# A change to a kernel

A Trainium2 kernel in raw Bass. Each change is traced through the code before it is run; then its result is given, and at the end why.

## The inputs

From the reference program:

~~~python
kernel_name = 'mk_xattn_ffn_d2_seqx_r4_5a370c'
~~~

The reference program's inputs, by name, type and shape:

~~~text
x: float32 [32, 128, 256]
ctx_1024: float32 [32, 128, 256]
mask_BxS_bk1: bool [32, 128]
L0_ffn_w12: float32 [8, 1024, 256]
L0_ffn_w3: float32 [8, 256, 512]
L0_ffn_gate_w: float32 [8, 256]
L1_ffn_w1: float32 [1024, 256]
L1_ffn_b1: float32 [1024]
L1_ffn_w2: float32 [256, 1024]
L1_ffn_b2: float32 [256]
~~~

## The kernel

This version passes the check below. Parts that the changes do not touch are left out, as marked.

~~~python
from contextlib import ExitStack
from functools import partial
from itertools import islice
import concourse.bass as bass
from concourse import mybir
ALU = mybir.AluOpType
ACT = mybir.ActivationFunctionType
DT = mybir.dt
F32, F32R, F16, BF16 = DT.float32, DT.float32r, DT.float16, DT.bfloat16
I32, U32, U8 = DT.int32, DT.uint32, DT.uint8
AX_X = mybir.AxisListType.X
P = 128
T = 32
D = 256
DC = D // P
# ... lines 16 to 19 left out
FC = F // P
Q = 4
NQ = T // Q
R = 2 * Q
NR = T // R
NB = 2 * T + E - 1
# ... lines 26 to 40 left out
READ = 8
# ... lines 42 to 46 left out
ROUND = 1.5 * 2.0 ** 23
LOW_MID = 0x4600
ROUND_LOW = ROUND + LOW_MID
# ... lines 50 to 53 left out
def after(eng, sem, count):
    if not (isinstance(count, int) and count <= 0):
        eng.wait_ge(sem, count)
# ... lines 57 to 113 left out
def build(nc, x, turned, c_rows, c_turned, mask, w12, w3, gate, w1, b1, w2, b2, out):
# ... lines 115 to 118 left out
    with whole:
# ... lines 120 to 123 left out
        PS = whole.enter_context(nc.psum_tensor("banks", [P, 8, 512], F32))
# ... lines 125 to 170 left out
def layer0(nc, beside, sem, sbm, PS, X1, ident, ident16, rowmask, zp, W12, W3, blk_slot, blk_row,
# ... lines 172 to 185 left out
    def block_values(eng, table, j, most):
        _, found = nc.values_load_multi_w_load_instructions(
            table[0:1, j:min(j + READ, NB)], engines=(eng,), min_val=0, max_val=most,
            skip_runtime_bounds_check_because="sums of counts that are at most the number of rows or experts")
        return found
    st = ExitStack()
    with st:
        def sb(name, shape, dt=F32):
            return st.enter_context(nc.sbuf_tensor(name, shape, dt))
# ... lines 195 to 206 left out
        ones = sb("ones", [P, P])
# ... lines 208 to 235 left out
        tot = sb("total", [P, 2, E])
# ... lines 237 to 244 left out
        both = sb("both", [P, T, E], F16)
# ... lines 246 to 252 left out
        w_in = [sem(f"w_of_expert_in{e}") for e in range(E)]
# ... lines 254 to 290 left out
        for b, (x0, x1, z0, z1) in enumerate(batches):
# ... lines 292 to 312 left out
        route_of = {t: r for r, (t0, t1) in enumerate(ROUTES) for t in range(t0, t1)}
# ... lines 314 to 355 left out
        def sync(sp):
# ... lines 357 to 364 left out
            def load_w12(e):
                sp.dma_start(raw(0, slice(e, e + 1)), w12[:, e, :]).then_inc(w_in[e], 16)
            def load_w3(e):
                sp.dma_start(raw(1, slice(e, e + 1)), w3[:, e, :, :].rearrange("p c d -> p (c d)")).then_inc(w_in[e], 16)
# ... lines 369 to 436 left out
        def gpsimd(pool):
            pool.memset(ones[:, :], 1.0).then_inc(ones_made, 1)
            pool.memset(ident[:, :], 0.0).then_inc(ones_made, 1)
            pool.wait_ge(ones_made, 2)
            pool.affine_select(out=tri[:, :], in_=ones[:, :], compare_op=ALU.is_ge, fill=0.0,
# ... lines 442 to 446 left out
            pool.tensor_copy(ones16[:, :], ones[:, :]).then_inc(made, 1)
            pool.affine_select(out=lower16[:, :], in_=ones[:, :], compare_op=ALU.is_gt, fill=0.0,
# ... lines 449 to 520 left out
        def scalar(act):
            a = nc.scalar
            def square(e, n, count):
                after(act, squared, count - 1)
                act.wait_ge(w_in[e], 32)
                at = slice(e, e + 1)
                a.activation(junk[:, count % 2, :], raw(0, at)[:, n * 2 * H:(n + 1) * 2 * H] if n < 2 else raw(1, at), ACT.Square, accum_out=ss[:, 3 * e + n:3 * e + n + 1]).then_inc(squared, 1)
            def high_w(k, kind):
                after(act, w_low, NLOW * k - (3, 0)[kind] if k else 0)
                a.activation(part(kind, to[k], 0), raw(kind, own_slot[k]), ACT.Copy,
                             scale=by_rank[:, 7 + kind, k:k + 1]).then_inc(w_high, 1)
            def high_part(k, n):
                kind, c0, c1 = HIGHS[n]
                after(act, w_low, NLOW * k - (3, 0)[kind])
                a.activation(part(kind, to[k], 0)[:, c0:c1], raw(kind, own_slot[k])[:, c0:c1], ACT.Copy,
                             scale=by_rank[:, 7 + kind, k:k + 1]).then_inc(w_high, 1)
            def make_y(t):
# ... lines 538 to 540 left out
                a.activation(y[:, t % Q, 0:D], x_row(t), ACT.Identity, scale=nsc[:, c:c + 1],
                             bias=nbi[:, c:c + 1]).then_inc(y_made, 1)
            def make_z(t):
# ... lines 544 to 546 left out
                a.activation(z[:, t % 2, :], x_row(t), ACT.Identity, scale=nsc[:, c:c + 1],
                             bias=nbi[:, c:c + 1]).then_inc(z_made, 1)
# ... lines 549 to 556 left out
            def silu(j, u):
                after(act, g_made, j)
                act.wait_ge(h1_made, j + 1)
                a.activation(s[:, :], up_bank(j, 0), ACT.Silu, scale=blk_scale[:, 0, j:j + 1])\
# ... lines 561 to 565 left out
            def keep_y(j, u):
# ... lines 567 to 573 left out
                a.activation(X1[:, kept_at(j), :], PS[:, 6 + u, 0:D], ACT.Copy, scale=weight[:, j:j + 1]).then_inc(ye_made, 1)
# ... lines 575 to 620 left out
        def tensor(pe):
# ... lines 622 to 629 left out
            def gate_x(t):
# ... lines 631 to 633 left out
                for u in range(2):
                    for c in range(DC):
                        mm = pe.matmul(PS[:, 4 + n % 2, u * E:(u + 1) * E],
                                       cT[:, (t + u) % (2 * Q), (DC + c) * P:(DC + c + 1) * P], gT[:, c, :],
                                       start=(c == 0), stop=(c == DC - 1))
                mm.then_inc(xg_made, 1)
# ... lines 640 to 647 left out
            def rank(r):
# ... lines 649 to 655 left out
                for t in range(t0, t1):
                    mm = pe.matmul(bank[:, (t + 1 - t0) * E:], ones16[:, :],
                                   both[:, t:t + 1, :].broadcast_to([P, t1 - t, E]),
                                   start=False, stop=(t == t1 - 1), skip_group_check=True)
                mm.then_inc(ranked, 1)
            def total():
                pe.wait_ge(squared, 3 * E)
                pe.matmul(PS[:, 6, 0:3 * E], ones[:, :], ss[:, :], start=True, stop=True).then_inc(totalled, 1)
            def spread_out(again):
                n = NB - NB1 if again else NB1
                pe.wait_ge(tables, SPREAD2 if again else SPREAD1)
                pe.matmul(PS[:, SPARE_BANK if again else 6, 0:6 * n], ones[0:n, :], spread_of(again)[0:n, :, :].rearrange("p c j -> p (c j)"),
# ... lines 668 to 674 left out
            def up(j, u):
                for half, done in ((0, h1_made), (1, h2_made)):
                    for hc in range(HC):
                        at = half * H + hc * P
                        n = 0
                        for c in range(DC):
                            for zpart, wp in ((0, 0), (1, 0), (0, 1)):
                                k = zpart * DC + c
                                mm = pe.matmul(up_bank(j, half)[:, hc * P:(hc + 1) * P],
# ... lines 684 to 686 left out
                    mm.then_inc(done, 1)
            def down(j, u, e):
# ... lines 689 to 691 left out
                for c in range(HC):
                    for gg, wp in ((gh, 1), (gh, 0), (gl, 0)):
                        mm = pe.matmul(PS[:, 6 + u, 0:D], gg[:, u, c * P:(c + 1) * P],
# ... lines 695 to 699 left out
                mm.then_inc(yo_made, 1)
            pe.wait_ge(made, MADE)
            pe.wait_ge(gm_in, 32)
            for c in range(DC):
                mm = pe.matmul(PS[:, 7, 0:E], ones[:, :], gT[:, c, :], start=(c == 0), stop=(c == DC - 1))
            mm.then_inc(g_summed, 1)
            pe.wait_ge(set_up, SET_UP)
            for s0 in range(T + 1):
# ... lines 708 to 715 left out
                if s0 == TOTAL_STEP:
                    total()
# ... lines 718 to 748 left out
        def vector(dve):
# ... lines 750 to 839 left out
            def scale():
                ch = Chain(dve, scaled, 0)
                dve.wait_ge(totalled, 1)
                sums = PS[:, 6, 0:3 * E].rearrange("p (e three) -> p e three", three=3)
                ch.post(v.tensor_reduce(tot[:, 0, :], sums[:, :, 0:2], AX_X, ALU.add))
                ch.post(v.tensor_copy(tot[:, 1, :], sums[:, :, 2]))
# ... lines 846 to 890 left out
            def choose(r):
# ... lines 892 to 894 left out
                tt = slice(t0, t1)
# ... lines 896 to 899 left out
                def pick(logits, top, code, one_hot):
                    ch.join()
                    ch.post(v.tensor_reduce(top[:, tt], logits, AX_X, ALU.max))
# ... lines 903 to 910 left out
                    ch.post(v.tensor_reduce(code[:, tt], a1[:, 0:n, :], AX_X, ALU.max))
# ... lines 912 to 926 left out
            def put_down(r):
# ... lines 928 to 930 left out
                tt = slice(t0, t1)
# ... lines 932 to 939 left out
                for k, hot_k in enumerate((first, second)):
# ... lines 941 to 944 left out
                    ch.post(v.tensor_reduce(pos[:, tt, k], a4[:, 0:n, :], AX_X, ALU.add))
# ... lines 946 to 950 left out
            def put_told(r):
                dve.wait_ge(exped, r + 1)
                for p0, p1 in pieces[r]:
                    slots = slice(p0 % ZP, p0 % ZP + p1 - p0)
# ... lines 955 to 961 left out
            def block_tables():
# ... lines 963 to 986 left out
                ch.post(v.tensor_reduce(nblk, over, AX_X, ALU.add))
# ... lines 988 to 997 left out
                ch.post(v.tensor_reduce(bend, square, AX_X, ALU.add))
# ... lines 999 to 1009 left out
                ch.post(v.tensor_reduce(by_rank[:, 2:9, 0:E].rearrange("p c k -> p k c"), every, AX_X, ALU.add))
# ... lines 1011 to 1014 left out
                ch.post(v.tensor_tensor_scan(bend, ones[:, 0:E], blocks, 0.0, ALU.mult, ALU.add))
# ... lines 1016 to 1026 left out
                ch.post(v.tensor_reduce(found, hot[:, 0:E], AX_X, ALU.add))
# ... lines 1028 to 1038 left out
                ch.post(v.tensor_reduce(own[:, :], hots, AX_X, ALU.add))
# ... lines 1040 to 1050 left out
                keep_tables(ch, PS[:, 6, 0:6 * n], slice(0, NB1))
                assert ch.n == TABLE1, ch.n
            def keep_tables(ch, bank, cols):
                wide = bank.rearrange("p (c j) -> p c j", c=6)
                ch.post(v.tensor_copy(blk_row[:, cols], wide[:, 0, :]))
                ch.post(v.tensor_copy(blk_slot[:, cols], wide[:, 1, :]))
                ch.post(v.tensor_scalar(blk_code[:, cols], wide[:, 2, :], -1.0, float(E), ALU.mult, ALU.add))
                ch.post(v.tensor_copy(blk_scale[:, :, cols], wide[:, 3:6, :]))
            def late_tables():
# ... lines 1060 to 1079 left out
                for k in range(2):
# ... lines 1081 to 1085 left out
                    ch.post(v.tensor_reduce(ended[:, k, :], over[:, k, :, :], AX_X, ALU.add))
                    yield
                for k in range(2):
# ... lines 1089 to 1093 left out
                    ch.post(v.tensor_reduce(ends_of[:, 1 + k, :], ranks[:, k, :, :], AX_X, ALU.add))
# ... lines 1095 to 1099 left out
                ch.post(v.tensor_tensor_scan(bend, ones[:, 0:K], length, 0.0, ALU.mult, ALU.add))
# ... lines 1101 to 1109 left out
                ch.post(v.tensor_reduce(found, hot[:, 0:K], AX_X, ALU.add))
# ... lines 1111 to 1120 left out
                ch.post(v.tensor_reduce(led, moved_on, AX_X, ALU.add))
# ... lines 1122 to 1125 left out
                ch.post(v.tensor_reduce(own[:, :], hots, AX_X, ALU.add))
# ... lines 1127 to 1137 left out
                keep_tables(ch, PS[:, SPARE_BANK, 0:6 * n], slice(NB1, NB))
# ... lines 1139 to 1160 left out
            def weigh(b):
                cols = slice(READ * b, min(READ * b + READ, NB))
                n = cols.stop - cols.start
                ch = Chain(dve, weighed, WEIGH * b)
                dve.wait_ge(told_got, 16 * cols.stop)
                ch.post(v.tensor_tensor(hit[:, 0:n], told_in[:, cols, 1], blk_code[:, cols], ALU.is_equal))
                ch.link(v.tensor_scalar(share[:, 0:n], told_in[:, cols, 2], 1.0, None, ALU.add))
                ch.post(v.scalar_tensor_tensor(out=aim[:, 0:n], in0=hit[:, 0:n], scalar=-float(T * P),
                                               in1=told_in[:, cols, 0], op0=ALU.mult, op1=ALU.add))
                ch.post(v.reciprocal(share[:, 0:n], share[:, 0:n]))
                ch.link(v.tensor_tensor(hit[:, 0:n], hit[:, 0:n], told_in[:, cols, 2], ALU.max))
                ch.post(v.tensor_tensor(dest[:, cols], aim[:, 0:n], spill[:, cols], ALU.max))
                ch.link(v.tensor_tensor(share[:, 0:n], share[:, 0:n], blk_scale[:, 2, cols], ALU.mult))
                ch.link(v.tensor_tensor(weight[:, cols], hit[:, 0:n], share[:, 0:n], ALU.mult))
# ... lines 1175 to 1177 left out
            for b, (x0, x1, z0, z1) in enumerate(batches):
# ... lines 1179 to 1200 left out
            for s0 in range(T + 1):
# ... lines 1202 to 1205 left out
                if s0 - 1 == TOTAL_STEP:
                    scale_links = scale()
# ... lines 1208 to 1218 left out
                for t in range(*x_stat_step.get(s0, (0, 0))):
# ... lines 1220 to 1227 left out
                for t in z_tiles.get(s0 - 1, ()):
# ... lines 1229 to 1235 left out
                if s0 in low_step:
                    links()
                    for piece in low_step[s0]:
                        low_w(*piece)
                for _ in range(NORM):
                    links()
                if s0 == TABLE_STEP + 2:
                    advance(table, 1)
                if s0 - 2 in route_end:
                    scale_gaps(route_end.index(s0 - 2))
                if s0 - 3 in route_end:
                    put_told(route_end.index(s0 - 3))
            dve.wait_ge(tables, TABLE1)
            e = list(block_values(mybir.EngineType.DVE, blk_slot, 0, E))
            hold(0, 0)
            x1_moments(T - 1)
            hold(1, 1)
            for piece in ((0, 4), (1, 0), (1, 1)):
                low_w(*piece)
            choice_links = choose(LAST)
            put_links = table_links = iter(())
            def more(j):
                if j < RANK_AT:
                    advance(choice_links, 1)
                elif PUT_AT <= j < TABLE_AT:
                    advance(put_links, 1)
                elif TABLE_AT < j:
                    advance(table_links, 1)
            hidden(0, 0)
            hold(2, 0)
            rest_g(0, 0)
            weigh(0)
            for j in range(NB):
                u = j % 2
                if j == RANK_AT:
                    advance(choice_links, PICK)
                    scale_gaps(LAST)
                if j == PUT_AT:
                    put_links = put_down(LAST)
                if j == TABLE_AT:
                    advance(put_links, PUT)
                    put_told(LAST)
                    tell_tails()
                    table = late_tables()
                    table_links = islice(table, SECOND_LINKS)
                if j == SPREAD_AT:
                    advance(table_links, SECOND_LINKS)
                if j == SPREAD_AT + 2:
                    advance(table, 1)
                if j + 3 < NB:
                    hold(j + 3, 1 - u)
                    if j < SPREAD_AT:
                        more(j)
                if j + 1 < NB:
                    hidden(j + 1, 1 - u)
                    if j < SPREAD_AT:
                        more(j)
                for piece in low_at.get(j, ()):
                    low_w(*piece)
                if j + 1 < NB:
                    rest_g(j + 1, 1 - u)
                    if j < SPREAD_AT:
                        more(j)
                if (j + 2) % READ == 0 and j + 2 < NB:
                    weigh((j + 2) // READ)
                if SUMS_AT <= j < SUMS_AT + EARLY:
                    beside["sum"](dve, j - SUMS_AT)
# ... lines 1303 to 1308 stand in the diff
            return st.enter_context(nc.sbuf_tensor(name, shape, dt))
        w1q = sb("w1_ternary", [P, DC, F], F16)
        w2q = sb("w2_ternary", [P, FC, D], F16)
        wmean = sb("w_means", [P, 2])
        wmore = sb("w_means_by_step", [P, 2])
        magic = sb("magic", [P, 3])
        b3 = sb("b1_parts", [P, F], F32R)
        b2b = sb("b2_rows", [P, D])
        st3 = sb("x3_moments", [P, T, 6])
        low_sel = sb("mid_shares", [P, 2], F16)
        one16 = sb("ones16_ffn", [P, P], F16)
        w2mid = sb("w2_mid_parts", [P, D], F16)
        b1c = sb("b1_in", [P, F // P])
        bhl = sb("b1_high_low", [P, 2, F // P], F32R)
        cs = zp[:, :, :].rearrange("p z d -> p (z d)")[:, 0:R * D].bitcast(F32).rearrange("p (t d) -> p t d", t=R)
        small_home = zp[:, :, :].rearrange("p z d -> p (z d)")[:, R * D + Q * D:].bitcast(F32)
        early_rows = [late_tile[:, 0:Q * D].rearrange("p (t d) -> p t d", t=Q),
                      zp[:, :, :].rearrange("p z d -> p (z d)")[:, R * D:R * D + Q * D].bitcast(F32)
                      .rearrange("p (t d) -> p t d", t=Q)]
# ... lines 1328 to 1334 stand in the diff
        qs = sb("q_neg", [P, R, D])
        ne = sb("neg_scores", [P, Q, P])
        least = sb("neg_max", [P, Q])
        pr = sb("exps", [P, Q, P])
        pT = sb("exps_T", [P, 2, P])
        total = sb("exp_sums", [P, Q])
        inv = sb("exp_invs", [P, Q])
        stt = small_home[:, 0:6 * T].rearrange("p (t s) -> p t s", s=6)
        var, rst, gap = (small_home[:, n:n + R] for n in range(6 * T, 6 * T + 3 * R, R))
        small = small_home[:, 7 * T:7 * T + 2 * R].rearrange("p (k n) -> p k n", k=2)
        qsc, qbi = small_home[:, 8 * T:9 * T], small_home[:, 9 * T:10 * T]
        b_in, b1_moved = sem("b_in"), sem("b1_moved")
        b3_made = sem("b1_parts")
        r_in = [sem(f"rows_in{k}") for k in range(RB // Q)]
        w_in = [sem("w1_in"), sem("w2_in")]
        w_summed, w_total, scales_made, magic_made, w_round, w_sign = (sem("w_" + n) for n in (
            "summed", "totalled", "scales", "magic", "rounded", "ternary"))
        x2_own, x2_stat, norms_made, q_made = (sem("a1_" + n) for n in ("x2", "x2_stat", "norms", "q"))
        qt_made, qt_kept, sc_made, ne_made, p_made = (sem("a1_" + n) for n in (
            "q_turned", "q_turned_kept", "scores", "neg_scores", "exps"))
        pt_made, pt_kept, inv_made, o_made, x3_made, x3_stat = (sem("a1_" + n) for n in (
            "pt_made", "pt_kept", "inverse", "out", "x3", "x3_stat"))
        LINKS = VARIANCE_N + RSQRT_N + 3
        NORM_N = VARIANCE_N + RSQRT_N
        def normed(b):
            return LINKS * (b + 1)
        NORMS = ((0, R), (R, EARLY), (EARLY, EARLY + Q), (EARLY + Q, EARLY + R), (EARLY + R, T))
        norm_of = [[t0 <= t < t1 for t0, t1 in NORMS].index(True) for t in range(T)]
        taken_at = {t - EARLY + Q: [t] for t in range(EARLY, T)}
        summed = list(range(EARLY)) + [t for s in range(T) for t in taken_at.get(s, ())]
        sums_done = {t: i + 1 for i, t in enumerate(summed)}
        d = sb("x_centred", [P, R, D])
        xb = sb("x_plus_b2", [P, R, D])
        t1 = sb("x_rounded", [P, Q, D])
        x1T = sb("x_steps_T", [P, 2, DC * P], F16)
        h = sb("hidden_ffn", [P, R, F])
        junk = sb("squares", [P, F], BF16)
        t2 = sb("h_rounded", [P, Q, F])
        hT = sb("h_steps_T", [P, 2, FC * P], F16)
        fin = sb("rows_out", [P, Q, D])
        fmean, fvar, frst, ftmp, fgap = (sb("ffn_" + n, [P, T]) for n in ("mean", "var", "rst", "tmp", "gap"))
        am, al, be, am2, k1, k2, ss = (sb("ffn_" + n, [P, R]) for n in (
            "amax", "alpha", "beta", "amax2", "k1", "k2", "squares"))
        a1, ar, ial, a2, r2, v2, tm2, ah, g2 = (sb("ffn_" + n, [P, Q]) for n in (
            "clip", "scaled", "alpha_inv", "clip2", "rst2", "var2", "tmp2", "scaled2", "gap2"))
        ial3 = sb("ffn_alpha_inv_parts", [P, Q, 3], F32R)
        ialT = sb("ffn_alpha_inv_T", [P, 2, Q * P], F32R)
        w_mid, w2_mid = sem("w_mid_sums"), sem("w2_mid_parts")
        fnorms, d_made, xb_made, am_made, t1_made, links1 = (sem("f_" + n) for n in (
            "norms", "centred", "x_b2", "amax", "x_rounded", "links1"))
        xt_made, xt_kept, h_made, gelu_made, sq_made, am2_made = (sem("f_" + n) for n in (
            "xt_made", "xt_kept", "h_psum", "gelu", "squares", "amax2"))
        links2, t2_made, ht_made, ht_kept, y_made, fin_made = (sem("f_" + n) for n in (
            "links2", "h_rounded", "ht_made", "ht_kept", "y_psum", "final"))
        o_out = [sem(f"out_stored{k}") for k in range(Q)]
        bt_made, bt_kept, r2_made = sem("f_alpha_turned"), sem("f_alpha_kept"), sem("f_h_rsqrt")
        RS = 12
        HB = tuple((t, t + Q) for t in range(0, T - Q, Q)) + ((T - Q, T - Q // 2), (T - Q // 2, T))
        h_batch = [[t0 <= t < t1 for t0, t1 in HB].index(True) for t in range(T)]
        h_ended = {t1: n for n, (t0, t1) in enumerate(HB)}
        NORMED = tuple((t, t + R) for t in range(0, T, R))
        L1, L2 = 7, 4
        LATE = 9
        XT, BT, YS, SC = 7, 6, (5, 0), (2, 6)
        def low_half(a):
            return a.bitcast(F16).rearrange("p (d two) -> p d two", two=2)[:, :, 0]
        def at(i, k):
# ... lines 1402 to 1449 left out
        def make_q(act, i, k):
# ... lines 1451 to 1453 left out
            nc.scalar.activation(qs[:, k, :], x_row(i, k), ACT.Identity, scale=qsc[:, t:t + 1],
                                 bias=qbi[:, t:t + 1]).then_inc(q_made, 1)
# ... lines 1456 to 1459 left out
        if True:
            def sync(sp):
# ... lines 1462 to 1473 left out
                def load_w(n, part):
                    cols = slice(part * 512, (part + 1) * 512)
                    sp.dma_start(wst[:, n, cols], (w1, w2)[n].rearrange("p c w -> p (c w)")[:, cols]).then_inc(w_in[n], 16)
# ... lines 1477 to 1491 left out
                for t in range(R, T, 2):
# ... lines 1493 to 1496 left out
                    if t == 2 * R:
                        sp.wait_ge(b1_moved, 32)
                        sp.wait_ge(magic_made, 9)
# ... lines 1500 to 1507 left out
            def gpsimd(pool):
                norms(pool, 1)
                pool.memset(ones[:, :], 1.0).then_inc(magic_made, 1)
                pool.memset(magic[:, 0:1], ROUND).then_inc(magic_made, 1)
                pool.memset(magic[:, 1:2], -ROUND).then_inc(magic_made, 1)
                pool.memset(one16[:, :], 1.0).then_inc(magic_made, 1)
                for n, value in enumerate((-4.0, -2.0)):
                    pool.memset(low_sel[:, n:n + 1], value).then_inc(magic_made, 1)
                pool.memset(magic[:, 2:3], -LOW_OFFSET).then_inc(magic_made, 1)
                pool.memset(b3[:, :].bitcast(F32), 0.0).then_inc(magic_made, 1)
                pool.memset(ialT[:, :, :].bitcast(F32), 0.0).then_inc(magic_made, 1)
# ... lines 1519 to 1529 left out
                def add_b2(t):
                    after(pool, fin_made, t - (R - 1))
                    pool.wait_ge(x3_made, T)
                    pool.wait_ge(b_in, 16)
                    pool.tensor_tensor(xb[:, t % R, :], X1[:, t, :], b2b[:, :], ALU.add).then_inc(xb_made, 1)
                def ffn_norms(n):
                    t0, t1 = NORMED[n]
                    cols = slice(t0, t1)
                    pool.wait_ge(x3_stat, t1)
                    ch = Chain(pool, fnorms, NORM_N * n)
                    vr, y, u = (a[:, cols] for a in (fvar, frst, ftmp))
                    yield from variance(pool, ch, st3[:, cols, :], fmean[:, cols], u, vr, 1.0 + RMS_EPS,
                                        LN_EPS * RMS_EPS)
                    yield from rsqrt_small(pool, ch, y, vr, u, fgap[:, cols])
                    assert ch.n == NORM_N
                for b in range(2, len(NORMS)):
                    norms(pool, b)
                advance(ffn_norms(0), NORM_N)
                for t in range(R):
                    centre(t)
                advance(ffn_norms(1), NORM_N)
                advance(ffn_norms(2), NORM_N)
                for t in range(3):
                    round_x(t)
                    centre(t + R)
                last_norms = ffn_norms(3)
                def rsqrt_h(b):
                    t0, t1 = HB[b]
                    cols = slice(t0 % R, t0 % R + t1 - t0)
                    ch = Chain(pool, r2_made, RS * b)
                    y, w, u, g = (a[:, t0 % Q:t0 % Q + t1 - t0] for a in (r2, v2, tm2, g2))
                    after(pool, links2, L2 * min(b, T // Q - 1))
                    pool.wait_ge(sq_made, t1)
                    ch.link(pool.tensor_scalar(w, ss[:, cols], 1.0 / F, RMS_EPS, ALU.mult, ALU.add))
                    yield
                    yield from rsqrt_small(pool, ch, y, w, u, g)
                    assert ch.n == RS
                links = iter(())
                for s in range(T + Q):
                    if s + 3 < T:
                        round_x(s + 3)
                    advance(links, 3)
                    if s + R + 3 < T:
                        centre(s + R + 3)
                    advance(links, 3)
                    if s >= Q:
                        add_b2(s - Q)
                    advance(last_norms, 3)
                    if s in h_ended:
                        advance(links, RS)
                        links = rsqrt_h(h_ended[s])
                    advance(links, 3 if s < T - Q else RS)
            def scalar(act):
                a = nc.scalar
                def keep_turned(i, k):
                    after(act, sc_made, R * i + (k - 1))
                    act.wait_ge(qt_made, R * i + (k + 1))
                    a.activation(qT[:, k % 2, :], PS[:, k % 2, 0:D], ACT.Copy).then_inc(qt_kept, 1)
                def exps(i, k):
                    after(act, pt_made, R * i + (k - 3))
                    after(act, inv_made, R * i + (k - 3))
                    act.wait_ge(ne_made, R * i + (k + 1))
                    a.activation(pr[:, k % Q, :], ne[:, k % Q, :], ACT.Exp, scale=-1.0,
                                 bias=least[:, k % Q:k % Q + 1], accum_out=total[:, k % Q:k % Q + 1]).then_inc(p_made, 1)
                def keep_pt(i, k):
                    after(act, o_made, R * i + (k - 1))
                    act.wait_ge(pt_made, R * i + (k + 1))
# ... lines 1597 to 1623 stand in the diff
                    act.wait_ge(magic_made, 9)
                    after(act, h_made, Q * (b - 1))
                    act.wait_ge(bt_made, b + 1)
                    a.activation(ialT[0:3, b % 2, :], PS[0:3, BT, :], ACT.Copy).then_inc(bt_kept, 1)
                def gelu(t):
                    after(act, t2_made, t - (R - 1))
                    act.wait_ge(h_made, t + 1)
                    a.activation(h[:, t % R, :], PS[:, 1:3, :].rearrange("p a b -> p (a b)"), ACT.Gelu,
                                 scale=al[:, t % R:t % R + 1]).then_inc(gelu_made, 1)
                def square(t):
                    if t % Q == 0:
                        after(act, r2_made, RS * (t // Q - 2) + 1)
                    after(act, sq_made, t)
                    act.wait_ge(gelu_made, t + 1)
                    a.activation(junk[:, :], h[:, t % R, :], ACT.Square, accum_out=ss[:, t % R:t % R + 1]).then_inc(sq_made, 1)
                def keep_ht(t):
                    after(act, y_made, t - 1)
                    act.wait_ge(ht_made, t + 1)
                    a.activation(hT[:, t % 2, :], PS[:, 3 + t % 2, :].bitcast(F16), ACT.Copy).then_inc(ht_kept, 1)
                keep_b(0)
                for s in range(T + LATE):
                    if 1 <= s <= T:
                        square(s - 1)
                    if s < T:
                        gelu(s)
                    if s % Q == 2 and s + 2 < T:
                        keep_b(s // Q + 1)
                    if 0 <= s - 6 < T:
                        keep_ht(s - 6)
            def tensor(pe):
                def turn(i, k):
                    after(pe, qt_kept, R * i + (k - 1))
                    pe.wait_ge(q_made, R * i + (k + 1))
                    for c in range(DC):
                        mm = pe.transpose(PS[:, k % 2, c * P:(c + 1) * P], qs[:, k, c * P:(c + 1) * P], ident[:, :])
                    mm.then_inc(qt_made, 1)
                def scores(i, k):
                    after(pe, ne_made, R * i + (k - 1))
                    pe.wait_ge(qt_kept, R * i + (k + 1))
                    if i == 0 and k == 1:
                        pe.wait_ge(handed_on, NB)
                    pe.wait_ge(c_in[k // 2], 32 * i + (32 + c_before[k // 2]))
                    for c in range(DC):
                        mm = pe.matmul(PS[:, SC[k % 2], 0:P], qT[:, k % 2, c * P:(c + 1) * P],
                                       cTs[:, k, c * P:(c + 1) * P], start=(c == 0), stop=(c == DC - 1))
                    mm.then_inc(sc_made, 1)
                def turn_p(i, k):
                    after(pe, pt_kept, R * i + k)
                    for _ in range(3):
                        pe.matmul(PS[:, 3, P:4 * P], ident16[:, :], ident16[:, :].unsqueeze(1).broadcast_to([P, 3, P]),
                                  start=True, stop=True)
                    pe.wait_ge(p_made, R * i + (k + 1))
                    pe.transpose(PS[:, 3, 0:P], pr[:, k % Q, :], ident[:, :]).then_inc(pt_made, 1)
                def product(i, k):
                    after(pe, x3_made, R * i + (k - 1))
                    pe.wait_ge(pt_kept, R * i + (k + 1))
                    pe.matmul(PS[:, 4 + k % 2, 0:D], pT[:, k % 2, :],
                              cs[:, k, :], start=True, stop=True)\
                        .then_inc(o_made, 1)
                def group(i):
                    for k in range(R):
                        at_tile(turn, i, k, 0)
# ... lines 1686 to 1699 stand in the diff
                    mm.then_inc(w_mid, 1)
                for i in range(NR):
                    group(i)
                mid_sums()
                group(NR)
                def turn_x(t):
                    after(pe, xt_kept, t)
                    pe.wait_ge(t1_made, t + 1)
                    for c in range(DC):
                        mm = pe.transpose(PS[:, XT, 0:P].bitcast(F16)[:, c * P:(c + 1) * P],
                                          low_half(t1[:, t % Q, c * P:(c + 1) * P]), ident16[:, :])
                    mm.then_inc(xt_made, 1)
                def turn_b(b):
                    pe.wait_ge(links1, L1 * (b + 1))
                    after(pe, bt_kept, b)
                    for n in range(Q):
                        mm = pe.transpose(PS[0:3, BT, n * P:(n + 1) * P], ial3[:, n, :].bitcast(F32), ident[:, :])
                    mm.then_inc(bt_made, 1)
                def up(t):
                    if t % Q == 0:
                        pe.wait_ge(bt_kept, t // Q + 1)
                    after(pe, gelu_made, t)
                    pe.wait_ge(xt_kept, t + 1)
                    for c in range(DC):
                        for half in range(2):
                            pe.matmul(PS[:, 1 + half, :], x1T[:, t % 2, c * P:(c + 1) * P],
                                      w1q[:, c, half * 512:(half + 1) * 512], start=(c == 0), stop=False)
                    for half in range(2):
                        mm = pe.matmul(PS[:, 1 + half, :], ialT[:, t // Q % 2, (t % Q) * P:(t % Q + 1) * P],
                                       b3[:, half * 512:(half + 1) * 512], start=False, stop=True)
                    mm.then_inc(h_made, 1)
                def turn_h(t):
                    if t == 0:
                        pe.wait_ge(pt_kept, T)
                        pe.wait_ge(x3_made, T)
                    after(pe, ht_kept, t - 1)
                    pe.wait_ge(t2_made, t + 1)
                    for c in range(FC):
                        mm = pe.transpose(PS[:, 3 + t % 2, :].bitcast(F16)[:, c * P:(c + 1) * P],
                                          low_half(t2[:, t % Q, c * P:(c + 1) * P]), ident16[:, :])
                    mm.then_inc(ht_made, 1)
                def down(t):
                    after(pe, fin_made, t - 1)
                    pe.wait_ge(ht_kept, t + 1)
                    bank = PS[:, YS[t % 2], 0:D]
                    pe.matmul(bank, one16[0:2, :], w2mid[0:2, :], start=True, stop=False)
                    for c in range(FC):
                        mm = pe.matmul(bank, hT[:, t % 2, c * P:(c + 1) * P], w2q[:, c, :], start=False, stop=(c == FC - 1))
                    mm.then_inc(y_made, 1)
                pe.wait_ge(w2_mid, 1)
                pe.wait_ge(ne_made, T)
                turn_b(0)
                turn_x(0)
                pe.wait_ge(b1_moved, 64)
                pe.wait_ge(qt_kept, T)
                for s in range(T + LATE):
                    if s + 1 < T:
                        turn_x(s + 1)
                    if s < T:
                        up(s)
                    if s % Q == 1 and s + 3 < T:
                        turn_b(s // Q + 1)
                    if 0 <= s - 7 < T:
                        down(s - 7)
                    if 0 <= s - 5 < T:
                        turn_h(s - 5)
            def vector(dve):
                v = nc.vector
                def masked(i, k):
                    after(dve, p_made, R * i + (k - 3))
                    dve.wait_ge(sc_made, R * i + (k + 1))
                    v.tensor_scalar(ne[:, k % Q, :], PS[:, SC[k % 2], 0:P], rowmask[:, at(i, k)], HUGE, ALU.add, ALU.min,
                                    accum_out=least[:, k % Q:k % Q + 1]).then_inc(ne_made, 1)
                def invert(i, k):
                    after(dve, x3_made, R * i + (k - 3))
                    dve.wait_ge(p_made, R * i + (k + 1))
                    v.reciprocal(inv[:, k % Q:k % Q + 1], total[:, k % Q:k % Q + 1]).then_inc(inv_made, 1)
                def add_out(i, k):
                    dve.wait_ge(o_made, R * i + (k + 1))
                    dve.wait_ge(inv_made, R * i + (k + 1))
                    v.scalar_tensor_tensor(out=x_row(i, k), in0=PS[:, 4 + k % 2, 0:D], scalar=inv[:, k % Q:k % Q + 1],
                                           in1=x_row(i, k), op0=ALU.mult, op1=ALU.add).then_inc(x3_made, 1)
                def moments_x3(i, k):
                    apart(dve, x3_made, R * i + (k + 1))
                    v.bn_stats(st3[:, at(i, k), :].rearrange("p a s -> p (a s)"), x_row(i, k)).then_inc(x3_stat, 1)
                def group(i):
                    for k in range(R):
                        s = R * i + k
                        at_tile(masked, i, k, 1)
                        for t in taken_at.get(s, ()):
                            sum_own(dve, t)
                        at_tile(add_out, i, k, 5)
                        at_tile(invert, i, k, 3)
                        at_tile(moments_x3, i, k, 6)
                        for t in taken_at.get(s, ()):
# ... lines 1795 to 1803 stand in the diff
                        if T - Q <= s < T + Q:
# ... lines 1805 to 1810 stand in the diff
                    dve.wait_ge(b3_made, 1)
                    v.tensor_tensor(bhl[:, 1, :], b1c[:, :], bhl[:, 0, :].bitcast(F32), ALU.subtract).then_inc(b3_made, 1)
                def mean_of(n):
                    dve.wait_ge(w_total, n + 1)
                    v.tensor_scalar(wmean[:, n:n + 1], PS[:, 7, n:n + 1], 1.0 / (D * F), QUANT_EPS, ALU.mult, ALU.max)\
                        .then_inc(scales_made, 1)
                    dve.wait_ge(scales_made, 2 * n + 1)
                    v.reciprocal(rec[:, n:n + 1], wmean[:, n:n + 1]).then_inc(scales_made, 1)
                def largest_x(t):
                    dve.wait_ge(d_made, t + 1)
                    v.tensor_reduce(am[:, t % R:t % R + 1], d[:, t % R, :], AX_X, ALU.max, apply_absolute_value=True)\
                        .then_inc(am_made, 1)
                def scale_x(b):
                    c0 = b % 2 * Q
                    cols = slice(c0, c0 + Q)
                    if b == 0:
                        dve.wait_ge(scales_made, 5)
                    dve.wait_ge(am_made, Q * b + Q)
                    dve.wait_ge(fnorms, NORM_N * (Q * b // R + 1))
                    after(dve, t1_made, Q * (b - 1))
                    after(dve, gelu_made, Q * (b - 1))
                    after(dve, bt_made, b)
                    ch = Chain(dve, links1, L1 * b)
                    ch.post(v.tensor_scalar(a1[:, :], am[:, cols], QUANT_EPS * (RMS_EPS * LN_EPS) ** 0.5, 1.0 / 127.0,
                                            ALU.max, ALU.mult))
                    ch.post(v.tensor_tensor(ar[:, :], am[:, cols], frst[:, Q * b:Q * b + Q], ALU.mult))
                    yield
                    ch.join()
                    ch.post(v.reciprocal(k1[:, cols], a1[:, :]))
                    ch.post(v.tensor_scalar(al[:, cols], ar[:, :], QUANT_EPS, wmore[:, 0:1], ALU.max, ALU.mult))
                    yield
                    ch.join()
                    ch.post(v.reciprocal(ial[:, :], al[:, cols]))
                    yield
                    ch.join()
                    ch.post(v.tensor_copy(ial3[:, :, 0:2], ial[:, :].unsqueeze(2).broadcast_to([P, Q, 2])))
                    yield
                    ch.join()
                    ch.post(v.tensor_tensor(ial3[:, :, 2], ial[:, :], ial3[:, :, 0].bitcast(F32), ALU.subtract))
                    assert ch.n == L1
                def keep_xt(t):
                    after(dve, h_made, t - 1)
                    dve.wait_ge(xt_made, t + 1)
                    v.tensor_scalar(x1T[:, t % 2, :], PS[:, XT, 0:P].bitcast(F16), -LOW_OFFSET, None, ALU.add).then_inc(xt_kept, 1)
                def largest_h(t):
                    dve.wait_ge(gelu_made, t + 1)
                    v.tensor_reduce(am2[:, t % R:t % R + 1], h[:, t % R, :], AX_X, ALU.max, apply_absolute_value=True)\
                        .then_inc(am2_made, 1)
                def scale_h(b):
                    t0, t1 = HB[b]
                    cols = slice(t0 % R, t0 % R + t1 - t0)
                    own = slice(t0 % Q, t0 % Q + t1 - t0)
                    ch = Chain(dve, links2, L2 * b)
                    dve.wait_ge(am2_made, t1)
                    ch.post(v.tensor_scalar(a2[:, own], am2[:, cols], QUANT_EPS * RMS_EPS ** 0.5, 1.0 / 127.0, ALU.max, ALU.mult))
                    yield
                    ch.join()
                    ch.post(v.reciprocal(k2[:, cols], a2[:, own]))
                    yield
                    dve.wait_ge(r2_made, RS * (b + 1))
                    ch.join()
                    ch.post(v.tensor_tensor(ah[:, own], am2[:, cols], r2[:, own], ALU.mult))
                    yield
                    ch.join()
                    ch.post(v.tensor_scalar(be[:, cols], ah[:, own], QUANT_EPS, wmore[:, 1:2], ALU.max, ALU.mult))
                    assert ch.n == L2
                def round_h(t):
                    after(dve, ht_made, t - (Q - 1))
# ... lines 1879 to 1963 left out
~~~

## The check

Each version is built for the chip and then run in the instruction-level simulator with its race detector on. The run must end, and the outputs must be finite and agree with the reference within bounds. A version can fail by a data race, a semaphore race, a deadlock, NaN or inf, wrong values, a read of memory that it has not written, or a refusal by the build. The simulator fills memory that was never written with NaN and refuses most reads of bytes that still belong to an earlier tile.

## Change 1, to the kernel above

~~~diff
--- before.py
+++ after.py
@@ -1303,6 +1303,11 @@
     return sync, gpsimd, scalar, tensor, vector, all_handed, rows_in, w_in, [32] * R, work, win_made, ye_made
 RB = 2 * R
 def layer1(nc, beside, sem, PS, X1, ident, ident16, rowmask, zp, token_rows, cd, ctd, b1, b1_rows, b2, w1, w2, od, steps_done, x_in, c_in, c_before, late_tile, held, handed_on):
+    W_PARTS, MAGIC = 4, 7
+    quarters = [(n, q) for n in range(2) for q in range(W_PARTS)]
+    size_at = {16 + m: quarters[2 * m:2 * m + 2] for m in range(W_PARTS)}
+    round_at = {20 + m: quarters[2 * m:2 * m + 2] for m in range(W_PARTS)}
+    sign_at = {21 + m: [nq] for m, nq in enumerate(quarters)}
     st = ExitStack()
     with st:
         def sb(name, shape, dt=F32):
@@ -1328,7 +1333,7 @@
         cTs = sb("c1_T_in", [P, R, DC * P])
         ones = sb("ones_ffn", [P, P])
         wst = sb("w_ffn_in", [P, 2, DC * F])
-        sums = sb("abs_sums", [P, 2])
+        sums = sb("abs_sums", [P, 2, W_PARTS])
         rec = sb("w_scales", [P, 2])
         rows = sb("expert_rows_in", [P, RB, D])
         qT = sb("q_T", [P, 2, D])
@@ -1597,27 +1602,19 @@
                     a.activation(pT[:, k % 2, :], PS[:, 3, 0:P], ACT.Copy).then_inc(pt_kept, 1)
                 def wq(n):
                     return (w1q, w2q)[n][:, :, :].rearrange("p c d -> p (c d)")
-                def size_w(n):
-                    act.wait_ge(w_in[n], 64)
-                    a.activation(wq(n), wst[:, n, :], ACT.Abs, accum_out=sums[:, n:n + 1]).then_inc(w_summed, 1)
-                def round_w(n):
-                    act.wait_ge(magic_made, 7)
-                    act.wait_ge(scales_made, 2 * n + 2)
-                    a.activation(wst[:, n, :], wst[:, n, :], ACT.Identity, scale=rec[:, n:n + 1],
-                                 bias=magic[:, 0:1]).then_inc(w_round, 1)
-                def sign_w(n):
-                    act.wait_ge(w_round, n + 1)
-                    a.activation(wq(n), wst[:, n, :], ACT.Sign, bias=magic[:, 1:2]).then_inc(w_sign, 1)
+                def sign_w(n, q):
+                    act.wait_ge(magic_made, MAGIC)
+                    act.wait_ge(w_round, W_PARTS * n + q + 1)
+                    cols = slice(q * 512, (q + 1) * 512)
+                    a.activation(wq(n)[:, cols], wst[:, n, cols], ACT.Sign, bias=magic[:, 1:2]).then_inc(w_sign, 1)
                 def group(i):
                     for k in range(R):
                         at_tile(keep_turned, i, k, 0)
                         at_tile(partial(make_q, act), i, k, -1)
                         at_tile(exps, i, k, 2)
                         at_tile(keep_pt, i, k, 3)
-                        if i == 2 and k < 2:
-                            size_w(k)
-                        if (i == 2 and k >= 6) or (i == 3 and k < 2):
-                            (round_w, sign_w)[k % 2]((k + 2) // 2 % 2)
+                        for n, q in sign_at.get(R * i + k, ()):
+                            sign_w(n, q)
                 for i in range(NR + 1):
                     group(i)
                 def keep_b(b):
@@ -1686,14 +1683,17 @@
                         at_tile(scores, i, k, 1)
                         at_tile(turn_p, i, k, 3)
                         at_tile(product, i, k, 4)
-                        if i == 2 and k in (2, 3):
-                            total(k - 2)
+                        if i == 2 and k in (2, 4):
+                            total(k // 2 - 1)
                 def total(n):
                     pe.wait_ge(magic_made, 7)
-                    pe.wait_ge(w_summed, n + 1)
-                    pe.matmul(PS[:, 7, n:n + 1], ones[:, :], sums[:, n:n + 1], start=True, stop=True).then_inc(w_total, 1)
+                    pe.wait_ge(w_summed, W_PARTS * (n + 1))
+                    for q in range(W_PARTS):
+                        mm = pe.matmul(PS[:, 7, n:n + 1], ones[:, :], sums[:, n, q:q + 1], start=(q == 0),
+                                       stop=(q == W_PARTS - 1))
+                    mm.then_inc(w_total, 1)
                 def mid_sums():
-                    pe.wait_ge(w_sign, 2)
+                    pe.wait_ge(w_sign, 2 * W_PARTS)
                     pe.wait_ge(scales_made, 4)
                     for c in range(FC):
                         mm = pe.matmul(PS[0:2, 7, 0:D], low_sel[:, :], w2q[:, c, :], start=(c == 0), stop=(c == FC - 1))
@@ -1795,9 +1795,12 @@
                             moments_x(dve, t)
                         if s == 3:
                             b1_parts()
-                        if s == 21:
-                            for n in range(2):
-                                mean_of(n)
+                        for n, q in size_at.get(s, ()):
+                            size_w(n, q)
+                        if s in (19, 21):
+                            mean_of((s - 19) // 2)
+                        for n, q in round_at.get(s, ()):
+                            round_w(n, q)
                         if s == 22:
                             dve.wait_ge(scales_made, 4)
                             v.tensor_scalar(wmore[:, :], wmean[:, :], LOW_STEP / 127.0, None, ALU.mult).then_inc(scales_made, 1)
@@ -1805,6 +1808,16 @@
                             largest_x(s - (T - Q))
                         if T <= s < T + Q:
                             advance(first_x, 2)
+                def size_w(n, q):
+                    if q == 0:
+                        dve.wait_ge(w_in[n], 64)
+                    v.tensor_reduce(sums[:, n, q:q + 1], wst[:, n, q * 512:(q + 1) * 512], AX_X, ALU.add,
+                                    apply_absolute_value=True).then_inc(w_summed, 1)
+                def round_w(n, q):
+                    dve.wait_ge(scales_made, 2 * n + 2)
+                    cols = slice(q * 512, (q + 1) * 512)
+                    v.tensor_scalar(wst[:, n, cols], wst[:, n, cols], rec[:, n:n + 1], ROUND, ALU.mult, ALU.add)\
+                        .then_inc(w_round, 1)
                 def b1_parts():
                     dve.wait_ge(b1_moved, 16)
                     v.tensor_copy(bhl[:, 0, :], b1c[:, :]).then_inc(b3_made, 1)
~~~

### Trace

1. The hunks in order.
 - New tables in layer1: `W_PARTS, MAGIC = 4, 7`, `quarters`, `size_at`, `round_at`, `sign_at`.
 - `sums` grows from [P, 2] to [P, 2, 4].
 - ACT loses `size_w` and `round_w`; `sign_w(n, q)` works on 512 columns, placed by `sign_at`.
 - PE: `total(n)` moves from k 2, 3 to k 2, 4 of group 2, waits `w_summed` 4(n+1), and sums four matmuls into `PS[:, 7, n:n+1]`. `mid_sums` waits `w_sign` 8.
 - DVE: takes over `size_w` and `round_w`; `mean_of` runs at s 19 and 21 rather than both at 21.

2. Tables by hand. `quarters` is (0,0)..(0,3),(1,0)..(1,3).
 - `size_at`: 16 has (0,0),(0,1); 17 has (0,2),(0,3); 18 has (1,0),(1,1); 19 has (1,2),(1,3).
 - `round_at`: the same pairs at 20, 21, 22, 23.
 - `sign_at`: one quarter each at 21 to 28.
 The `w1q` and `w2q` rows hold 2048 elements, since F is 1024 by the two 512-wide halves of `up`. Four quarters of 512 cover them exactly.

3. Operands. `size_w` reduces [P, 512] F32 to [P, 1] F32 on DVE, the same form as `largest_x`. `round_w` takes `rec[:, n:n+1]` plus the immediate `ROUND`; the Trainium skill allows an fp32 immediate beside a [P, 1] scalar, and `masked` mixes them in the same way. The matmul operands stay F32 with one output column. Legal.

4. Values. Does multiply-then-add on DVE round differently from the ACT affine? ACT used one fused rounding; DVE may round the product first. That moves a result only within an ulp of a half-integer tie, so the integers agree almost everywhere. The four-matmul sum starts at q 0 and stops at q 3, giving the whole absolute sum. Closed.

5. First writes. Each `sums[:, n, q]` is written by `size_w` before `total(n)`: the count reaches 4 after (0,3) and 8 after (1,3). `ones` is covered by `magic_made` 7, and so is `magic[:, 1:2]`, the third memset, in `sign_w`. `w1q` and `w2q` lose only the junk Abs write; `mid_sums` waits for all eight signs. `wst` is read after `w_in[n]` 64, four DMAs of 16. No unwritten read appears.

6. In-place hazard on `wst`. `round_w(0, q)` waits `scales_made` 2, which follows `w_total` 1, which follows `w_summed` 4, so the reads of matrix 0 are finished. For matrix 1 the chain is `scales_made` 4, `w_total` 2, `w_summed` 8. `sign_w(n, q)` waits `w_round` 4n+q+1, the exact count. Closed by those waits.

7. Deadlock. DVE at 19 needs `w_total` 1, issued by PE at step 18 after `w_summed` 4 from DVE step 17. DVE at 21 needs `w_total` 2, issued by PE at 20, needing DVE step 19. ACT at 21 needs `w_round` 1 from DVE step 20; the last sign, at 28, needs 8 from DVE step 23. `wmore` at 22 waits for 4 and makes the fifth count that `scale_x` wants. `at_tile` is left out; reading its last argument as a lag in tiles, nothing points forward. No cycle.

8. PSUM bank 7. `mean_of(0)` reads `PS[:, 7, 0:1]` on DVE; `total(1)` writes `PS[:, 7, 1:2]` on PE. The columns differ, but the bank and all four quadrants are shared. The Trainium skill states that a TensorE write and a VectorE read on one bank and quadrant collide even at disjoint columns, and that the hardware does not arbitrate. Before the change both means ran at step 21, behind `masked` of tile 20, whose `sc_made` 21 comes from PE after both totals. PE finishes matmuls in program order, so that read was ordered after `total(1)`.

9. What orders them now? At s 19 DVE runs, in printed order:
 - `for n, q in size_at.get(s, ())`: sizes (1,2) and (1,3), taking `w_summed` to 8;
 - then `if s in (19, 21): mean_of(...)`, which waits `w_total` 1 and reads bank 7.
 PE's `total(1)` waits `w_summed` 8, already satisfied before `mean_of(0)` issues its read. It does not wait `scales_made`. In the other direction, `mean_of(0)` waits only for `w_total` 1, so it does not wait for `total(1)`.

10. Could another PE wait in or before step 20 close it?
 - `scores` of tile 19 waits `ne_made` 18: `masked` of tile 17, DVE step 18.
 - `turn_p` of tile 17 waits `p_made` 18; that exp needs `ne_made` 18 and `inv_made` 14, both earlier than the mean.
 - `product` of tile 16 waits `x3_made` 15, the `add_out` of tile 14 in DVE step 19, issued before the size lines and `mean_of`.
 - `turn` of tile 20 waits `q_made` 21, from ACT step 19, ahead of any `sign_w`. The lines at the head of `make_q` are left out, but no printed count ties them to `scales_made`.
 None follows `mean_of(0)`. In the reverse direction, DVE before the mean in step 19 needs `sc_made` 19 and `o_made` 15, from PE no later than step 19, before `total(1)`.

11. Timing makes it close as well: PE can already be parked at `w_summed` 8, and when size (1,3) completes, PE starts `total(1)` while DVE starts the bank 7 read. The second pair is sound: `mean_of(1)` waits `w_total` 2, and `mid_sums` waits `scales_made` 4 before writing bank 7.

12. Forecast: semaphores, counts, shapes and values all close. The one open pair is `mean_of(0)` reading bank 7 against `total(1)` writing it, unordered on every schedule by the printed waits. The likely failure is a PSUM bank conflict reported as a race. The remaining doubt is whether disjoint columns in one bank are flagged when the two accesses do not overlap in time.

Verdict before the run: it fails with a data race (chance of passing: 36 in 100).

### Result

The version failed with a data race.

~~~text
PsumBankConflict: PSUM bank conflict (core 0): PE WRITE(banks) and the earlier DVE READ(banks) both use PSUM bank 7, partitions 0-31, and nothing orders them: the earlier instruction is DVE instruction #973 and engine PE is only synchronized with DVE instructions through #972.
Prior Instruction I-19421 : DVE TensorScalarPtr wait:S[w_totalled]>=1 out=[dt.float32@w_means_set:[[2, 128], [1, 1]]] in=[dt.float32@banks_set+3584:[[4096, 128], [1, 1]], 0.000003814697265625, 0.00001] op0=AluOpType.mult reverse0=False op1=AluOpType.max reverse1=False apply_transpose=False is_tensor_scalar_addr=False is_scalar_tensor_tensor=False is_tensor_tensor_scan=False negate_second_output=False  update:S[w_scales]++1
Current Instruction I-14442 :  PE Matmult wait:S[w_summed]>=8 out=[dt.float32@banks_set+3585:[[4096, 128], [1, 1]]] in=[dt.float32@abs_sums_set+4:[[8, 128], [1, 1]], dt.float32@ones_ffn_set:[[128, 128], [1, 128]]] start_tensor_calc=True stop_tensor_calc=False tile_size=(128, 128) tile_position=(0, 0) 
~~~

## Trying a fix

Step 9 found this. The earlier DVE READ, which waits `w_totalled` 1, is `mean_of(0)`; the PE WRITE, which waits `w_summed` 8, is the first matmul of `total(1)`. PE is synchronized through #972, one short of the read at #973, so `total(1)` needs `scales_made` 1.

~~~diff
--- before.py
+++ after.py
@@ -1689,4 +1689,5 @@
                     pe.wait_ge(magic_made, 7)
                     pe.wait_ge(w_summed, W_PARTS * (n + 1))
+                    after(pe, scales_made, 2 * n - 1)
                     for q in range(W_PARTS):
                         mm = pe.matmul(PS[:, 7, n:n + 1], ones[:, :], sums[:, n, q:q + 1], start=(q == 0),
~~~

For n 0 the count is -1 and `after` emits nothing; for n 1 it is 1, posted by the bank 7 read itself. DVE step 19 needs only `total(0)` from PE step 18, so PE step 20 closes no cycle. The later `scales_made` increments follow the counted one. The main doubt is a fault after `total(1)` that this message hid: rounding on DVE, or the quartered signs. Chance of passing: 87 in 100.

The patched version passed the check.

The run confirms the cause and the new wait; the patched version was not run on a chip. The patch cures the fault and keeps the whole change. It gives up only that `total(1)` could start before the read of `mean_of(0)` ended. The forecast's "DVE step 19 needs only `total(0)`" is false: by step 10 it also needs `sc_made` 19 and `o_made` 15, both posted before `total(1)`. The hidden fault it feared did not appear.

## Why change 1 failed

The deciding rule comes from the PSUM page of the Trainium skill, and the check enforces it: a TensorE write and a VectorE read in one bank and quadrant at the same time collide even at disjoint columns, without arbitration. Before the change, the wait of `masked` on `sc_made` put both reads after both totals.

On a chip an overlap would raise `PSUM_COLLISION` and may corrupt the read. No chip run shows it here (not run).

The trace in hindsight. Steps 8 to 10 decided it, and their conclusion holds. One clause of step 9 says too much: `w_summed` 8 need not be satisfied before `mean_of(0)` issues its read, because `mean_of(0)` has no wait for size (1,3), which is only issued ahead of it. The pair is unordered either way. Steps 7, 8 and 10, the sentence above on the version before the change and the try's claim of no cycle rest on a lag assumed for the left-out `at_tile`. Step 10 rests also on the left-out head of `make_q` and on the left-out loads behind `c_in`, a wait of `scores` that it does not list; the failing run bears out step 10's conclusion. That result also settles the doubt in step 12: the check asks for an ordering, so disjoint columns are flagged without any overlap in time being shown. The second pair, which step 11 closed, raised no message in the patched version, and neither did the values of step 4.

To carry over. When a change moves a PSUM access of one engine relative to another engine's accesses to the same bank and quadrant, check that some wait or chain of waits still orders each such pair, in either direction, even when the columns are disjoint. Here a wait of the later matmul group on the semaphore that the read posts was enough.
